# A change to a kernel

A Trainium2 kernel in raw Bass. Each change is traced through the code before it is run; then its result is given, and at the end why.

## The inputs

From the reference program:

~~~python
kernel_name = 'mk_adaln_d2_jaxref_r8_f47d68'
~~~

The reference program's inputs, by name, type and shape:

~~~text
L0_attn_x: float32 [8, 512, 128]
L0_attn_w_in: float32 [256, 128]
L0_attn_b_in: float32 [256]
L0_attn_w_out: float32 [128, 128]
L0_attn_b_out: float32 [128]
L0_attn_m_in_w: float32 [512, 128]
L0_attn_conv_w: float32 [256, 1, 4]
L0_attn_conv_b: float32 [256]
L0_attn_xproj_w: float32 [40, 256]
L0_attn_dt_w: float32 [256, 8]
L0_attn_dt_b: float32 [256]
L0_attn_A_log: float32 [256, 16]
L0_attn_Dp: float32 [256]
L0_attn_m_out_w: float32 [128, 256]
L0_ffn_wg: float32 [128, 8]
L0_ffn_W1: float32 [8, 128, 512]
L0_ffn_b1: float32 [8, 512]
L0_ffn_W2: float32 [8, 512, 128]
L0_ffn_b2: float32 [8, 128]
L0_c: float32 [8, 128]
L0_wmod: float32 [128, 768]
L1_attn_W_qkv: float32 [384, 128]
L1_attn_W_o: float32 [128, 128]
L1_ffn_router_weight: float32 [16, 128]
L1_ffn_e_bias: float32 [16]
L1_ffn_gate_w: float32 [16, 64, 128]
L1_ffn_up_w: float32 [16, 64, 128]
L1_ffn_down_w: float32 [16, 128, 64]
L1_ffn_sh_gate_w: float32 [128, 128]
L1_ffn_sh_up_w: float32 [128, 128]
L1_ffn_sh_down_w: float32 [128, 128]
L1_c: float32 [8, 128]
L1_wmod: float32 [128, 768]
~~~

## The kernel

This version passes the check below. Parts that the changes do not touch are left out, as marked.

~~~python
from contextlib import ExitStack
import concourse.bass as bass
from concourse import mybir
F32 = mybir.dt.float32
BF16 = mybir.dt.bfloat16
U32 = mybir.dt.uint32
ALU = mybir.AluOpType
ACT = mybir.ActivationFunctionType
AX = mybir.AxisListType
ds = bass.ds
P = 128
B = 8
T = 512
N = B * T
NT = N // P
# ... lines 16 to 34 left out
CAP = int(N / E0 * 1.25) + 1
SLOTS = E0 * CAP
SLOT_TILES = -(-SLOTS // P)
ROWS = 107
RT = -(-CAP // ROWS)
HALF = -(-CAP // 2)
PACK2 = dict(wg=E0, ramp=E0, not_first=E0 * NT, overflow=NT, tri=P, ones=P, b2=E0 * P)
OFF2, WIDTH2 = offsets(PACK2)
HEADS, DK = 16, 8
# ... lines 44 to 53 left out
def setup_stage(nc, x, slots, pack1, W, xT, mod, convW, negA, sel, identb):
    w = lambda name: W[:, OFF1[name][0]:OFF1[name][1]]
    with ExitStack() as ctx:
        sb = lambda name, shape, dt=F32: ctx.enter_context(nc.sbuf_tensor(name, shape, dt))
        sem = lambda name: ctx.enter_context(nc.semaphore(name))
# ... lines 59 to 69 left out
        with nc.Block() as block:
            @block.sync
            def _(sp):
                sp.dma_start(W[:, :], pack1).then_inc(w_loaded, 16)
# ... lines 74 to 93 left out
            def _(act):
                act.wait_ge(w_loaded, 16)
                nc.scalar.activation(silu_c[:, :], W[:, OFF1["c0"][0]:OFF1["c1"][1]], ACT.Silu).then_inc(silu_ready, 1)
# ... lines 97 to 99 left out
                nc.scalar.copy(identb[:, :], w("ident")).then_inc(prepared, 1)
            @block.vector
            def _(dve):
                for i in range(NT // 4):
                    dve.wait_ge(xps_ready, i + 1)
                    nc.vector.tensor_copy(xT[:, i * 4 * P:(i + 1) * 4 * P], xps[i % 2][:, :]).then_inc(xT_ready, 1)
# ... lines 106 to 109 left out
                for layer in range(2):
                    nc.vector.tensor_scalar(scales[:, layer, :, 1, :], scales[:, layer, :, 1, :], 1.0, None, ALU.add).then_inc(mod_step, 1)
                    gate = scales[:, layer, :, 2, :]
                    nc.vector.tensor_scalar(gsign[:, layer], gate, 0.0, 2.0, ALU.is_ge, ALU.mult).then_inc(mod_step, 1)
                    nc.vector.scalar_tensor_tensor(gabs[:, layer], gate, -1.0, gate, ALU.mult, ALU.max).then_inc(mod_step, 1)
# ... lines 115 to 117 left out
                    nc.vector.scalar_tensor_tensor(gate, gsign[:, layer], -1.0, gabs[:, layer], ALU.add, ALU.mult).then_inc(mod_step, 1)
# ... lines 119 to 129 left out
def layernorm_stage(nc, tag, W, xT, hT, scale, shift):
# ... lines 131 to 134 left out
    with ExitStack() as ctx:
        sem = lambda name: ctx.enter_context(nc.semaphore(f"{tag}_{name}"))
# ... lines 137 to 145 left out
        with nc.Block() as block:
            @block.tensor
            def _(pe):
                for b in range(B + 2):
                    if b < B:
                        if b >= 4:
                            pe.wait_ge(copied, b - 3)
                        nc.tensor.matmul(xc[b % 4][:, :], center, tile(xT, b), start=True, stop=True).then_inc(xc_ready, 1)
# ... lines 154 to 169 left out
            def _(act):
                for b in range(B):
# ... lines 172 to 174 left out
                    nc.scalar.activation(sq[b % 2][:, :], tile(hT, b), ACT.Square).then_inc(sq_ready, 1)
                act.wait_ge(var_ready, B)
                nc.scalar.activation(sd[:, :], var[:, :], ACT.Sqrt, bias=eps).then_inc(sd_ready, 1)
                for b in range(B):
                    act.wait_ge(scaled, b + 1)
                    nc.scalar.activation(tile(hT, b), tile(hT, b), ACT.Identity, bias=shift(b)).then_inc(h_ready, 1)
            @block.vector
            def _(dve):
                for b in range(B):
                    dve.wait_ge(xc_ready, b + 1)
                    nc.vector.tensor_copy(tile(hT, b), xc[b % 4][:, :]).then_inc(copied, 1)
                dve.wait_ge(sd_ready, 1)
                nc.vector.reciprocal(rs[:, :], sd[:, :]).then_inc(rs_ready, 1)
                dve.wait_ge(copied, B)
                dve.wait_ge(sq_ready, B)
                for b in range(B):
                    dve.wait_ge(rb_ready, b + 1)
                    nc.vector.scalar_tensor_tensor(tile(hT, b), tile(hT, b), scale(b), rb[b % 2][:, :], ALU.mult, ALU.mult).then_inc(scaled, 1)
def mamba_inputs_stage(nc, W, hT, XP):
    w = lambda name: W[:, OFF1[name][0]:OFF1[name][1]]
    with ExitStack() as ctx:
        ps = [ctx.enter_context(nc.psum_tensor(f"xp_ps{i}", [P, T], F32)) for i in range(4)]
        sem = lambda name: ctx.enter_context(nc.semaphore(name))
        xp_ps_ready, xp_done, pad_done = sem("xp_ps_ready"), sem("xp_done"), sem("pad_done")
        with nc.Block() as block:
            @block.tensor
            def _(pe):
                with pe.Fori(0, B // 2) as i:
                    for k in range(4):
                        pe.wait_ge(xp_done, 4 * i + k + 1)
                        nc.tensor.matmul(ps[k][:, :], w("w_in")[:, (k % 2) * P:(k % 2 + 1) * P],
                                         hT[:, ds((2 * i + k // 2) * T, T)], start=True, stop=True).then_inc(xp_ps_ready, 1)
# ... lines 207 to 218 left out
def mamba_stage(nc, W, XP, convW, negA, sel):
    w = lambda name: W[:, OFF1[name][0]:OFF1[name][1]]
    with ExitStack() as ctx:
        sb = lambda name, shape, dt=F32: ctx.enter_context(nc.sbuf_tensor(name, shape, dt))
        ps = lambda name: ctx.enter_context(nc.psum_tensor(name, [P, T], F32))
        sem = lambda name: ctx.enter_context(nc.semaphore(name))
# ... lines 225 to 253 left out
        used = lambda u, k: 8 * u + 7 + place(u, k)
        bank = lambda u, k: banks[(k - 1 if u is None else 7 + place(u, k)) % 2]
        STEPS = {3: (1, 2), 5: (0,), 6: (3,), 7: (4,), 10: (5,), 11: (6,), 12: (7,)}
        def pe_step(pe, k, u, v, pv):
            pp = bank(u, k)
            if u is not None or k > 2:
                pe.wait_ge(pp_copied, (used(u, k) if u is not None else k - 1) - 1)
# ... lines 261 to 274 left out
            else:
                if k == 6:
                    pe.wait_ge(pp_copied, used(u, 5) + 1 if u is not None else 5)
# ... lines 278 to 304 left out
        def act_step(act, k, u, v, pv):
            pp = bank(u, k)
            act.wait_ge(pp_ready, used(u, k) + 1 if u is not None else k)
            if k == 0:
                nc.scalar.copy(XP[:, ds(u * XW + PAD, T)], pp[:, ::-1] if pv else pp[:, :]).then_inc(pp_copied, 1)
# ... lines 310 to 325 left out
            if k == 4:
                act.wait_ge(pp_copied, used(u, 4) + 1 if u is not None else 4)
# ... lines 328 to 330 left out
            if k == 7:
                act.wait_ge(pp_copied, used(u, 7) + 1 if u is not None else 7)
# ... lines 333 to 379 left out
        def dve_turn(dve, u, p, more):
# ... lines 381 to 392 left out
            dve.wait_ge(pp_ready, used(u, 0) + 1)
# ... lines 394 to 423 left out
        with nc.Block() as block:
            @block.tensor
            def _(pe):
# ... lines 427 to 437 left out
                pe.wait_ge(pp_copied, used(UNITS - 1, 0))
# ... lines 439 to 443 left out
            def _(act):
# ... lines 445 to 456 left out
                act.wait_ge(pp_ready, used(UNITS - 1, 0) + 2)
# ... lines 458 to 483 left out
def mamba_outputs_stage(nc, W, XP, xT, gate):
    w = lambda name: W[:, OFF1[name][0]:OFF1[name][1]]
    with ExitStack() as ctx:
        ps = [ctx.enter_context(nc.psum_tensor(f"wo_ps{i}", [P, T], F32)) for i in range(2)]
        gated = [ctx.enter_context(nc.sbuf_tensor(f"wo_gated{i}", [P, T], F32)) for i in range(2)]
        sem = lambda name: ctx.enter_context(nc.semaphore(name))
        wo_ready, gated_ready, res_done = sem("wo_ready"), sem("gated_ready"), sem("res_done")
        with nc.Block() as block:
            @block.tensor
            def _(pe):
                with pe.Fori(0, B // 2) as i:
                    for u in range(2):
# ... lines 496 to 498 left out
                        nc.tensor.matmul(ps[u][:, :], w("w_out"), XP[:, ds((2 * b + 2) * XW + PAD, T)], start=False, stop=True).then_inc(wo_ready, 1)
            @block.vector
            def _(dve):
                dve.sem_inc(gated_ready, 2)
                with dve.Fori(0, B // 2) as i:
                    for u in range(2):
# ... lines 505 to 507 left out
                        nc.vector.tensor_scalar(gated[u][:, :], ps[u][:, :], w("b_out"), gate(b), ALU.add, ALU.mult).then_inc(gated_ready, 1)
            @block.gpsimd
            def _(pool):
                pool.sem_inc(res_done, 2)
                with pool.Fori(0, B // 2) as i:
                    for u in range(2):
                        b = 2 * i + u
                        pool.wait_ge(gated_ready, b + 3)
                        nc.gpsimd.tensor_tensor(xT[:, ds(b * T, T)], xT[:, ds(b * T, T)], gated[u][:, :], ALU.add).then_inc(res_done, 1)
def route_stage(nc, W, W2, pack2, hT, slots, cw, gather_at):
    w = lambda name: W2[:, OFF2[name][0]:OFF2[name][1]]
    with ExitStack() as ctx:
        sb = lambda name, shape, dt=F32: ctx.enter_context(nc.sbuf_tensor(name, shape, dt))
        sem = lambda name: ctx.enter_context(nc.semaphore(name))
# ... lines 522 to 536 left out
        with nc.Block() as block:
# ... lines 538 to 565 left out
            def _(dve):
                done = [0]
                def then(ins):
                    done[0] += 1
                    ins.then_inc(step, 1)
# ... lines 571 to 610 left out
def experts_stage(nc, W, W2, slots, results, w1, b1, w2):
    w = lambda name: W2[:, OFF2[name][0]:OFF2[name][1]]
    NF = F0 // P
    parts = [(0, HALF), (HALF, CAP - HALF)]
    with ExitStack() as ctx:
        sb = lambda name, shape, dt=F32: ctx.enter_context(nc.sbuf_tensor(name, shape, dt))
        sem = lambda name: ctx.enter_context(nc.semaphore(name))
# ... lines 618 to 635 left out
        with nc.Block() as block:
            @block.sync
            def _(sp):
                for i in range(4):
                    sp.dma_start(stok[:, cuts[i]:cuts[i + 1], :], src[:, cuts[i]:cuts[i + 1], :]).then_inc(s_loaded[i], 16)
                with sp.Fori(0, E0 // 2) as i:
                    for q in range(2):
                        e = 2 * i + q
                        sp.wait_ge(O_ready, RT * e + RT)
                        sp.dma_start(W1R[q][:, :], w1[ds(e * P, P), :]).then_inc(w_loaded[q], 16)
                        sp.dma_start(B1R[q][:, :], b1[ds(e * P, P), :]).then_inc(w_loaded[q], 16)
                        sp.dma_start(W2R[q][:, :, :], w2[ds(e * F0, F0), :].rearrange("(c p) d -> p c d", p=P)).then_inc(w_loaded[q], 16)
            @block.tensor
            def _(pe):
# ... lines 650 to 662 left out
                with pe.Fori(0, E0 // 2) as i:
                    for q in range(2):
                        pe.wait_ge(w_loaded[q], 48 * i + 48)
                        for n, (at, wide) in enumerate(parts):
                            for f in range(NF):
                                k = 16 * i + 8 * q + 4 * n + f
                                pe.wait_ge(hs_ready, k + 1)
                                nc.tensor.matmul(psH[f][:, 0:wide], W1R[q][:, f * P:(f + 1) * P],
                                                 sT[:, ds((2 * i + q) * CAP + at, wide)], start=True, stop=True).then_inc(H_ready, 1)
                    for q in range(2):
                        pe.wait_ge(hs_ready, 16 * i + 8 * q + 12)
                        for r in range(RT):
                            rows = min(ROWS, CAP - r * ROWS)
# ... lines 676 to 692 left out
            def _(dve):
# ... lines 694 to 698 left out
                with dve.Fori(0, E0 // 2) as i:
                    for q in range(2):
                        for r in range(RT):
                            rows = min(ROWS, CAP - r * ROWS)
                            dve.wait_ge(O_ready, RT * (2 * i + q) + r + 1 + 2 * RT)
                            nc.vector.tensor_tensor(yt[0:rows, ds(((2 * i + q) * RT + r) * P, P)], psO[r % 2][0:rows, :],
                                                    w("b2")[0:rows, ds((2 * i + q) * P, P)], ALU.add).then_inc(yt_ready, 1)
            @block.gpsimd
            def _(pool):
                with pool.Fori(0, E0 // 2) as i:
                    for q in range(2):
                        pool.wait_ge(yt_ready, RT * (2 * i + q + 1) + 2)
                        full = (RT - 1) * ROWS
                        pool.dma_start(results[ds((2 * i + q) * CAP, full), :].rearrange("(r p) d -> p r d", p=ROWS),
                                       yt[0:ROWS, ds((2 * i + q) * RT * P, (RT - 1) * P)].rearrange("p (r d) -> p r d", d=P)).then_inc(stored, 16)
                        pool.dma_start(results[ds((2 * i + q) * CAP + full, CAP - full), :],
                                       yt[0:CAP - full, ds(((2 * i + q) * RT + RT - 1) * P, P)]).then_inc(stored, 16)
                pool.wait_ge(stored, 32 * E0)
def combine_stage(nc, W, results, cw, gather_at, xT, gate):
    with ExitStack() as ctx:
        sb = lambda name, shape, dt=F32: ctx.enter_context(nc.sbuf_tensor(name, shape, dt))
        sem = lambda name: ctx.enter_context(nc.semaphore(name))
# ... lines 721 to 724 left out
        with nc.Block() as block:
# ... lines 726 to 737 left out
            def _(pe):
                for i in range(NT // 4):
# ... lines 740 to 742 left out
                    for k in range(4):
                        last = nc.tensor.transpose(ps[i % 2][:, k * P:(k + 1) * P], scaled[:, 4 * i + k, :], W[:, 0:P])
                    last.then_inc(ps_ready, 1)
            @block.vector
            def _(dve):
                for i in range(NT // 4):
# ... lines 749 to 755 stand in the diff
    KR = MROW + 3
    PAIRS = HEADS // 2
    UNITS_T = 5 * PAIRS
    BEFORE, EACH = 11, 13
    with ExitStack() as ctx:
        sb = lambda name, shape, dt=F32: ctx.enter_context(nc.sbuf_tensor("a_" + name, shape, dt))
        ps = lambda name: ctx.enter_context(nc.psum_tensor("a_" + name, [P, T], F32))
        sem = lambda name: ctx.enter_context(nc.semaphore("a_" + name))
        W3 = sb("W3", [P, WIDTH3])
        mqk, mkq = sb("mqk", [P, P], BF16), sb("mkq", [P, P], BF16)
        qst = [sb(f"qst{i}", [KR, HEADS * T], BF16) for i in range(2)]
        kst = [sb(f"kst{i}", [KR, HEADS * T], BF16) for i in range(2)]
        parts = [sb(f"parts{x}", [P, 3, T], BF16) for x in "qk"]
        TA, TB, QR, R = sb("TA", [P, T]), sb("TB", [P, T]), sb("QR", [P, T]), sb("R", [P, T])
        HB = sb("HB", [P, T])
        VA = [sb(f"VA{i}", [P, QT, HEADS, 32]) for i in range(2)]
# ... lines 772 to 775 left out
        MX, NR = sb("MX", [P, QT, HEADS]), sb("NR", [P, QT, HEADS // 2])
        NMB = sb("NMB", [P, QT, 3, HEADS // 2], BF16)
        MTS = [sb(f"MTS{i}", [24, T], BF16) for i in range(2)]
# ... lines 779 to 783 left out
        mb_used, M_used, m_step, x_done = sem("mb_used"), sem("M_used"), sem("m_step"), sem("x_done")
# ... lines 785 to 788 left out
        st_loaded = [sem("st_loaded0"), sem("st_loaded1")]
        parts_stored, m_stored = sem("parts_stored"), [sem("m_storedA"), sem("m_storedB")]
        m_loaded = [sem("m_loadedA"), sem("m_loadedB")]
        def groups(half):
            first = half * HEADS // 2
            return [(j, first + h, n) for j, n in ((0, 4), (1, 2), (2, 1), (3, 1)) for h in range(0, HEADS // 2, n)]
        NG = len(groups(0))
        M_SLOTS = {3: (0, 0, 7), 4: (0, 7, 14), 5: (0, 14, NG), 6: (1, 0, 7), 7: (1, 7, 14), 8: (1, 14, NG)}
        BLOCKS = [[(0, 0, 0)], [(0, 1, 0), (0, 3, 384)], [(1, 0, 0)], [(1, 1, 0), (1, 3, 384)], [(0, 2, 0), (1, 2, 256)]]
        PLACE = {(h, i): (u, col) for u, bank in enumerate(BLOCKS) for h, i, col in bank}
# ... lines 799 to 805 stand in the diff
            kept = [x for x in order if (more_p or x[0] not in "qk") and (more_m or x not in ("V", "MA", "MB"))]
            return {x: n for n, x in enumerate(kept)}
        class Turn:
            def __init__(self, t, p, base, more_p=True, more_m=True):
                self.t, self.p, self.base, self.more_p, self.more_m = t, p, base, more_p, more_m
                self.use = uses(more_p, more_m)
        def turns(eng, body):
# ... lines 813 to 818 left out
            body(Turn(7, 1, at + len(last.use), more_p=False, more_m=False))
        def pe_use(pe, name, n, t2, p1):
            if n is not None:
                pe.wait_ge(mb_used, n)
            if name[0] in "qk":
                last = nc.tensor.matmul(mb[:, :], w("w" + name), hT[:, ds(t2 * T, T)], start=True, stop=True)
            elif name == "V":
                for i in range(QT):
                    last = nc.tensor.matmul(mb[:, i * P:(i + 1) * P], HB[:, i * P:(i + 1) * P], w("wv"), start=True, stop=True)
# ... lines 828 to 830 left out
            elif name[0] == "M":
                rows = mb[:, 0:T // 2].bitcast(BF16)
                for j in range(QT):
                    last = nc.tensor.transpose(rows[0:24, j * P:(j + 1) * P], NMB[:, j, :, :].rearrange("p s h -> p (s h)"), identb[:, :])
# ... lines 835 to 840 left out
        def pe_scores(pe, t, p, k):
            for u, bank in enumerate(BLOCKS):
# ... lines 843 to 851 left out
        def pe_maxima(pe, n0, p, half, a, b):
            for g, (j, h0, nh) in enumerate(groups(half)[a:b]):
# ... lines 854 to 857 left out
                for x in range(nh):
# ... lines 859 to 861 left out
                    last = nc.tensor.matmul(out[:, j * P:wide], identb[:, :], mqk[:, :], start=False, stop=True)
                last.then_inc(M_ready, 1)
        def pe_values(pe, t, p, g):
            pe.wait_ge(E_done, UNITS_T * t + 10 * g + 10)
            if g == 0:
                pe.wait_ge(mb_used, 9 if isinstance(t, int) and t == 0 else v_used(t))
# ... lines 868 to 878 left out
        def pe_turn(pe, c):
            for slot in SLOTS_T:
                if slot < PAIRS:
                    if slot == 4:
                        pe.wait_ge(m_loaded[1], 16 * c.t + 16)
                    pe_scores(pe, c.t, c.p, slot)
                elif c.more_m:
                    if slot == PAIRS:
                        pe.wait_ge(m_loaded[0], 16 * c.t + 32)
# ... lines 888 to 890 left out
                if slot in M_SLOTS and c.more_m:
                    half, a, b = M_SLOTS[slot]
                    if slot == 3:
                        pe.wait_ge(st_loaded[1 - c.p], st_count(c.t + 1, 1 - c.p))
                    pe_maxima(pe, 2 * NG * (c.t + 1) + half * NG + a, 1 - c.p, half, a, b)
                for name in LATE.get(slot, []):
                    pe_turn_use(pe, c, name)
                if slot % 2 == 0:
# ... lines 899 to 905 stand in the diff
            return LOADS // 2 * t + (LOADS if p == 0 else LOADS // 2)
        def pe_turn_use(pe, c, name):
            if name not in c.use:
                return
            if name[0] == "G":
                pe.wait_ge(O_copied, 4 * c.t + int(name[1]) + 1)
            if name == "V":
                pe.wait_ge(hb_ready, c.t + 2)
            if name in ("MA", "MB"):
                pe.wait_ge(m_step, 10 * (c.t + 1) + (5 if name == "MA" else 10))
            pe_use(pe, name, c.base + c.use[name], c.t + 2, 1 - c.p)
        def act_exps(act, t, p, k):
            for u in range(5):
# ... lines 919 to 921 left out
                    pair = PAIRS * t + k
                    if not isinstance(pair, int) or pair >= 4:
                        act.wait_ge(PV_done, 4 * t + k // 2 - 1)
                nc.scalar.activation(PT[k % 4][u][:, :], psS[(5 * k + u) % 4][:, :], ACT.Exp, scale=DK ** -0.5).then_inc(E_done, 1)
        def act_part(act, b, pb, step):
            x = step // 2
# ... lines 928 to 934 stand in the diff
                if slot < PAIRS:
                    act_exps(act, c.t, c.p, slot)
                elif c.more_m:
                    act_exps(act, c.t + 1, 1 - c.p, slot - PAIRS)
                if slot == 2 and c.more_m:
                    act.wait_ge(mb_ready, 9 if isinstance(c.t, int) and c.t == 0 else v_used(c.t))
                    nc.scalar.copy(HB[:, :], hT[:, ds((c.t + 1) * T, T)]).then_inc(hb_ready, 1)
                if slot in PART_SLOTS and c.more_p:
                    act_part(act, c.t + 2, c.p, PART_SLOTS[slot])
                if slot % 2 == 0:
# ... lines 945 to 948 left out
                    else:
                        act.wait_ge(mb_ready, c.base + c.use[f"G{slot // 2 - 3}"] + 1)
                    nc.scalar.copy(OT[(slot // 2 - 1) % 2][:, :], psO[:, :]).then_inc(O_copied, 1)
        def turn_base_before(c, g):
            if isinstance(c.t, int) and c.t == 7:
                prev = uses(False, True)
                return c.base - len(prev) + prev[f"G{g}"] + 1
            prev = uses(True, True)
            return c.base - EACH + prev[f"G{g}"] + 1
        def dve_maxima(dve, n0, t1, half, a, b):
            for g, (j, h0, nh) in enumerate(groups(half)[a:b]):
                dve.wait_ge(M_ready, n0 + g + 1)
                if a + g == 0 and (not isinstance(t1, int) or t1 > 0):
                    dve.wait_ge(m_step, 10 * t1 - 9 + 5 * half)
                src = psM[(half * NG + a + g) % 2][:, 0:nh * (j + 1) * P].rearrange("p (h k) -> p h k", h=nh)
                nc.vector.tensor_reduce(MX[:, j, h0:h0 + nh], src, AX.X, ALU.max).then_inc(M_used, 1)
            if b == NG:
                hs = slice(half * 8, half * 8 + 8)
                at = 10 * t1 + 5 * half
                v = nc.vector
                dve.wait_ge(M_used, 2 * NG * t1 + (half + 1) * NG)
# ... lines 970 to 978 left out
        def dve_use(dve, name, n, t, t2, p1):
            dve.wait_ge(mb_ready, n + 1)
            v = nc.vector
            if name[0] in "qk":
                swap = name.endswith("swap")
# ... lines 984 to 987 left out
                v.tensor_tensor((TB if swap else TA)[:, :], mb[:, :], w("sin" if swap else "cos"), ALU.mult).then_inc(mb_used, 1)
            elif name == "V":
                v.tensor_copy(VA[p1][:, :, :, 0:DK], mb[:, :].rearrange("p (i h r) -> p i h r", i=QT, r=DK)).then_inc(mb_used, 1)
            elif name[0] == "G":
                g = int(name[1])
                o = mb[:, :].rearrange("p (j c r) -> p j c r", j=QT, c=4)
                v.reciprocal(rec[:, :, :], o[:, :, :, DK]).then_inc(x_done, 1)
                dve.wait_ge(x_done, 4 * t + g + 1)
                v.tensor_tensor(OTK[:, :, 32 * g:32 * g + 32].rearrange("p j (c r) -> p j c r", c=4), o[:, :, :, 0:DK],
                                rec[:, :, :].unsqueeze(3).to_broadcast([P, QT, 4, DK]), ALU.mult).then_inc(mb_used, 1)
            elif name[0] == "M":
                half = "AB".index(name[1])
                rows = mb[:, 0:T // 2].bitcast(BF16)
                if not isinstance(t, int) or t >= 0:
                    dve.wait_ge(m_loaded[half], 16 * t + 16)
                v.tensor_copy(MTS[half][:, :], rows[0:24, :]).then_inc(mb_used, 1)
            elif name == "F":
                v.tensor_copy(OF[:, :], mb[:, :]).then_inc(mb_used, 1)
            else:
                x = xT[:, ds(t * T, T)]
                v.scalar_tensor_tensor(x, mb[:, :], gate(t), x, ALU.mult, ALU.add).then_inc(mb_used, 1)
        def dve_turn(dve, c):
            def use(name):
                if name in c.use:
                    dve_use(dve, name, c.base + c.use[name], c.t, c.t + 2, 1 - c.p)
            for slot in SLOTS_T:
                for name in EARLY.get(slot, []):
                    use(name)
                if slot in M_SLOTS and c.more_m:
                    half, a, b = M_SLOTS[slot]
                    dve_maxima(dve, 2 * NG * (c.t + 1) + half * NG + a, c.t + 1, half, a, b)
                for name in LATE.get(slot, []):
                    use(name)
            for name in TAIL:
                use(name)
        def pool_rope(pool, b, pb, x, used, used_prev):
            q, at = parts[x], 6 * b + 3 * x
            pool.wait_ge(mb_used, used)
            if x or not isinstance(b, int) or b > 0:
                pool.wait_ge(part_step, 4 * b + 2 * x)
            nc.gpsimd.tensor_tensor(QR[:, :], TA[:, :], TB[:, :], ALU.add).then_inc(rope_step, 1)
            pool.wait_ge(part_step, 4 * b + 2 * x + 1)
            nc.gpsimd.tensor_tensor(R[:, :], QR[:, :], q[:, 0, :], ALU.subtract).then_inc(rope_step, 1)
            pool.wait_ge(part_step, 4 * b + 2 * x + 2)
            nc.gpsimd.tensor_tensor(q[:, 2, :], R[:, :], q[:, 1, :], ALU.subtract).then_inc(rope_step, 1)
# ... lines 1033 to 1054 stand in the diff
            def _(sp):
                sp.dma_start(W3[:, :], pack3).then_inc(loaded, 16)
                sp.wait_ge(ones_ready, 1)
                for i in range(2):
                    sp.dma_start(kst[i][MROW:KR, :].rearrange("s (h t) -> s h t", h=HEADS),
                                 ones3[:, :].unsqueeze(1).to_broadcast([3, HEADS, T])).then_inc(ones_loaded, 16)
# ... lines 1061 to 1076 stand in the diff
                pe.wait_ge(loaded, 16)
                pe.wait_ge(act_init, 2)
                for n, (b, name) in enumerate([(b, name) for b in range(2) for name in PRO]):
                    pe_use(pe, name, n or None, b, 0)
                pe.wait_ge(hb_ready, 1)
                pe_use(pe, "V", 8, 0, 0)
                pe.wait_ge(st_loaded[0], LOADS)
                pe_maxima(pe, 0, 0, 0, 0, NG)
                pe.wait_ge(m_step, 5)
                pe_use(pe, "MA", 9, 0, 0)
                pe_maxima(pe, NG, 0, 1, 0, NG)
                pe.wait_ge(m_step, 10)
                pe_use(pe, "MB", 10, 0, 0)
                pe.wait_ge(m_loaded[0], 16)
# ... lines 1091 to 1095 left out
            def _(act):
# ... lines 1097 to 1099 left out
                nc.scalar.copy(HB[:, :], hT[:, 0:T]).then_inc(hb_ready, 1)
# ... lines 1101 to 1107 left out
            def _(dve):
                nc.vector.memset(ones3[:, :], 1.0).then_inc(ones_ready, 1)
                for n, (b, name) in enumerate([(b, name) for b in range(2) for name in PRO]):
# ... lines 1111 to 1114 left out
                dve_use(dve, "MA", 9, -1, 0, 0)
                dve_maxima(dve, NG, 0, 1, 0, NG)
                dve_use(dve, "MB", 10, -1, 0, 0)
                turns(dve, lambda c: dve_turn(dve, c))
            @block.gpsimd
            def _(pool):
                for i in range(2):
                    nc.gpsimd.memset(VA[i][:, :, :, :], 0.0).then_inc(pool_init, 1)
                pool.wait_ge(pool_init, 2)
                for i in range(2):
                    last = nc.gpsimd.memset(VA[i][:, :, :, DK], 1.0)
                last.then_inc(pool_init, 1)
# ... lines 1127 to 1136 stand in the diff
    with ExitStack() as ctx:
        sb = lambda name, shape, dt=F32: ctx.enter_context(nc.sbuf_tensor("g_" + name, shape, dt))
        sem = lambda name: ctx.enter_context(nc.semaphore("g_" + name))
        full = lambda name: sb(name, [P, NT, E1])
        scores, sc, masked, key, oh, chosen = (full(n) for n in ("scores", "sc", "masked", "key", "oh", "chosen"))
        pair = sb("pair", [P, NT, GROUPS, 6])
        gs, grank = sb("gs", [P, NT, GROUPS]), sb("grank", [P, NT, GROUPS])
# ... lines 1144 to 1152 left out
        with nc.Block() as block:
# ... lines 1154 to 1157 left out
            def _(pe):
                pe.wait_ge(loaded, 16)
                for t in range(NT):
                    last = nc.tensor.matmul(psL[:, t, :], hT[:, t * P:(t + 1) * P], w("router"), start=True, stop=True)
                last.then_inc(logits_ready, 1)
                pe.wait_ge(step, STEPS)
                for i in range(NT // 4):
                    if i >= 2:
                        pe.wait_ge(cT_ready, i - 1)
                    for k in range(4):
                        last = nc.tensor.transpose(cps[i % 2][:, k * P:(k + 1) * P],
                                                   cparts[:, 4 * i + k, :, :].rearrange("p s e -> p (s e)"), identb[:, :])
# ... lines 1170 to 1180 left out
            def _(dve):
                done = [0]
                def then(ins):
                    done[0] += 1
                    ins.then_inc(step, 1)
# ... lines 1186 to 1234 left out
def group_experts_stage(nc, W4, hT, spread, cT, xT, gate):
    w = lambda name: W4[:, OFF4[name][0]:OFF4[name][1]]
    with ExitStack() as ctx:
        sb = lambda name, n: [ctx.enter_context(nc.sbuf_tensor(f"f_{name}{i}", [P, T], F32)) for i in range(n)]
        ps = lambda name, n: [ctx.enter_context(nc.psum_tensor(f"f_{name}{i}", [P, T], F32)) for i in range(n)]
        sem = lambda name: ctx.enter_context(nc.semaphore("f_" + name))
# ... lines 1241 to 1245 left out
        with nc.Block() as block:
            @block.tensor
            def _(pe):
                pe.sem_inc(D_done, 3)
                with pe.Fori(0, B // 2) as i:
                    for q in range(2):
                        b = 2 * i + q
                        h = hT[:, ds(b * T, T)]
                        for c in range(FC + LAG):
# ... lines 1255 to 1262 left out
                            if c < RC:
                                nc.tensor.matmul(psC[c % 2][:, :], spread[:, c * P:(c + 1) * P], cT[:, ds(b * T, T)], start=True, stop=True).then_inc(C_ready, 1)
# ... lines 1265 to 1282 left out
            def _(dve):
# ... lines 1284 to 1286 left out
                with dve.Fori(0, B // 2) as i:
                    for q in range(2):
# ... lines 1289 to 1304 left out
                        nc.vector.scalar_tensor_tensor(x, psY[q][:, :], gate(b), x, ALU.mult, ALU.add).then_inc(x_done, 1)
def output_stage(nc, W, xT, out):
    w = lambda name: W[:, OFF1[name][0]:OFF1[name][1]]
    with ExitStack() as ctx:
        ps = [ctx.enter_context(nc.psum_tensor(f"out_ps{i}", [P, 4 * P], F32)) for i in range(2)]
        tok = ctx.enter_context(nc.sbuf_tensor("out_tok", [P, NT, P], F32))
        sem = lambda name: ctx.enter_context(nc.semaphore(name))
# ... lines 1312 to 1334 left out
def program(nc, ins, out):
    with ExitStack() as ctx:
        sb = lambda name, shape, dt=F32: ctx.enter_context(nc.sbuf_tensor(name, shape, dt))
        W = sb("W", [P, WIDTH1])
        xT = sb("xT", [P, N])
        mod = sb("mod", [P, 2, 6, B])
        modv = lambda layer, j: (lambda b: mod[:, layer, j, :][:, ds(b, 1)])
        identb = sb("identb", [P, P], BF16)
        with ExitStack() as mamba:
# ... lines 1344 to 1348 left out
            setup_stage(nc, ins["x"], ins["slots"], ins["pack1"], W, xT, mod, convW, negA, sel, identb)
            with nc.sbuf_tensor("hT0", [P, N], F32) as hT:
                layernorm_stage(nc, "ln0", W, xT, hT, modv(0, 1), modv(0, 0))
                mamba_inputs_stage(nc, W, hT, XP)
            mamba_stage(nc, W, XP, convW, negA, sel)
            mamba_outputs_stage(nc, W, XP, xT, modv(0, 2))
        slots, results = ins["slots"], ins["results"]
        with ExitStack() as moe:
            msb = lambda name, shape, dt=F32: moe.enter_context(nc.sbuf_tensor(name, shape, dt))
            W2, cw, gather_at = msb("W2", [P, WIDTH2]), msb("cw", [P, NT]), msb("gather_at", [P, NT], U32)
            with nc.sbuf_tensor("hT1", [P, N], F32) as hT:
                layernorm_stage(nc, "ln1", W, xT, hT, modv(0, 4), modv(0, 3))
                route_stage(nc, W, W2, ins["pack2"], hT, slots, cw, gather_at)
            experts_stage(nc, W, W2, slots, results, ins["w1"], ins["b1"], ins["w2"])
# ... lines 1363 to 1369 stand in the diff
            spread, cT = fsb("spread", [48, RC * P], BF16), fsb("cT", [48, N], BF16)
            layernorm_stage(nc, "ln3", W, xT, hT, modv(1, 4), modv(1, 3))
            group_route_stage(nc, W4, ins["pack4"], hT, identb, spread, cT)
            group_experts_stage(nc, W4, hT, spread, cT, xT, modv(1, 5))
        output_stage(nc, W, xT, out)
def kernel(**inputs):
    import numpy as np
    import concourse.bacc as bacc
    from concourse.bass_utils import run_bass_kernel_spmd
    a = {k: np.asarray(v) for k, v in inputs.items()}
    f = np.float32
    halves = lambda m: np.ascontiguousarray(m.reshape(2, P, -1).transpose(1, 0, 2).reshape(P, -1))
    eye = np.eye(P, dtype=f)
    part = {}
    part["ident"], part["center"] = eye, eye - f(1 / P)
    part["mean"], part["eps"] = np.full((P, P), 1 / P, f), np.full((P, 1), EPS, f)
    part["pick"] = (np.arange(P)[:, None] % 32 == np.arange(32)[None, :]).astype(f)
    for n in range(2):
        part[f"c{n}"], part[f"wmod{n}"] = a[f"L{n}_c"].T, a[f"L{n}_wmod"]
    m = {k[8:]: v for k, v in a.items() if k.startswith("L0_attn_")}
    part["w_in"], part["b_in"] = m["w_in"].T, halves(m["b_in"])
    part["conv_b"], part["m_in"] = halves(m["conv_b"]), m["m_in_w"].T
    part["conv_w"] = np.broadcast_to(m["conv_w"][:, 0, :].T.reshape(1, -1), (P, KC * NCH * P))
    xp = m["xproj_w"]
    part["xproj"] = halves(np.concatenate([xp[RANK:]] * 3 + [xp[:RANK]], 0).T)
    dtw = np.zeros((P, NCH * P), f)
    dtw[96:96 + RANK] = m["dt_w"].T
    part["dt_w"], part["dt_b"] = dtw, halves(m["dt_b"])
    part["a_log"], part["d_skip"] = halves(m["A_log"]), halves(m["Dp"])
    part["m_out"], part["w_out"], part["b_out"] = halves(m["m_out_w"].T), m["w_out"].T, m["b_out"][:, None]
    m0 = {k[7:]: v for k, v in a.items() if k.startswith("L0_ffn_")}
    part["wg"] = m0["wg"]
    part["ramp"] = np.broadcast_to(np.arange(E0, 0, -1, dtype=f), (P, E0))
    part["not_first"] = np.broadcast_to(np.tile(np.arange(NT) > 0, E0).astype(f), (P, E0 * NT))
    part["overflow"] = (SLOT_TILES * P + np.arange(N).reshape(NT, P).T).astype(f)
# ... lines 1405 to 1419 stand in the diff
    m = {k[7:]: v for k, v in a.items() if k.startswith("L1_ffn_")}
    part["router"] = m["router_weight"].T
    part["e_bias"] = np.broadcast_to(m["e_bias"], (P, E1))
    part["ramp16"] = np.broadcast_to(np.arange(E1, 0, -1, dtype=f), (P, E1))
    part["before"] = np.broadcast_to(np.tril(np.ones((GROUPS, GROUPS), f), -1).reshape(-1), (P, GROUPS * GROUPS))
    part["spread"] = (np.arange(P)[:, None] % E1 == np.arange(RC * P)[None, :] // I1).astype(f)
    part["gate_w"] = np.concatenate([m["gate_w"].reshape(E1 * I1, P), m["sh_gate_w"]], 0).T
    part["up_w"] = np.concatenate([m["up_w"].reshape(E1 * I1, P), m["sh_up_w"]], 0).T
    down = np.concatenate([m["down_w"].transpose(0, 2, 1).reshape(E1 * I1, P), m["sh_down_w"].T], 0)
    part["down_w"] = down.reshape(FC, P, P).transpose(1, 0, 2).reshape(P, FC * P)
    arrays = {"pack4": np.concatenate([part[k] for k in PACK4], 1), "pack3": np.concatenate([part[k] for k in PACK3], 1),
              "w1": m0["W1"].reshape(E0 * P, F0), "w2": m0["W2"].reshape(E0 * F0, P),
              "b1": m0["b1"].reshape(E0, F0 // P, P).transpose(0, 2, 1).reshape(E0 * P, -1),
              "pack2": np.concatenate([part[k] for k in PACK2], 1),
              "x": a["L0_attn_x"].reshape(N, P),
              "pack1": np.concatenate([part[k] for k in PACK1], 1)}
    arrays = {k: np.ascontiguousarray(v) for k, v in arrays.items()}
# ... lines 1437 to 1444 stand in the diff
    r = run_bass_kernel_spmd(nc, [{f"in_{k}": v for k, v in arrays.items()}], core_ids=[0])
    return r.results[0]["out"].reshape(B, T, P)
~~~

## The check

Each version is built for the chip and then run in the instruction-level simulator with its race detector on. The run must end, and the outputs must be finite and agree with the reference within bounds. A version can fail by a data race, a semaphore race, a deadlock, NaN or inf, wrong values, a read of memory that it has not written, or a refusal by the build. The simulator fills memory that was never written with NaN and refuses most reads of bytes that still belong to an earlier tile. The race detector takes semaphore waits and drains, with what follows from them, as order. Queue order serves between TensorE's matmuls and transposes, except in the row-tile case below; on another engine it does not order a compute instruction's write after an earlier compute instruction's read, whatever the distance. It also counts as data races, when nothing orders them, two engines on one PSUM bank and 32-partition quadrant, reads included; two matmuls from different row tiles of one tiling mode into one bank and quadrant; and two Pool instructions in which different Q7 cores both read or both write the same 16 partitions, the cores being counted from each operand's start partition. A wait on an engine's compute instruction covers its earlier compute instructions. Most reads of SBUF or PSUM bytes last written under another tensor's name are refused, padding included.

## Change 1, to the kernel above

~~~diff
--- before.py
+++ after.py
@@ -749,7 +749,7 @@
                     dve.wait_ge(ps_ready, i + 1)
                     x = xT[:, i * T:(i + 1) * T]
                     nc.vector.scalar_tensor_tensor(x, ps[i % 2][:, :], gate(i), x, ALU.mult, ALU.add).then_inc(res_done, 1)
-def attention_stage(nc, W, pack3, scratch, m_scratch, hT, xT, identb, gate):
+def attention_stage(nc, W, pack3, scratch_q, scratch_k, m_scratch, hT, xT, identb, gate):
     w = lambda name: W3[:, OFF3[name][0]:OFF3[name][1]]
     ident = W[:, 0:P]
     MROW = 72
@@ -799,7 +799,7 @@
         EARLY = {2: ["q"], 3: ["q_swap"], 4: ["k"], 5: ["k_swap", "G1"], 6: ["MA"], 7: ["G2"], 9: ["G3", "MB"]}
         LATE = {3: ["G0"], 4: ["V"]}
         TAIL = ["F", "O"]
-        PART_SLOTS = {4: 0, 5: 1, 7: 2, 8: 3}
+        PART_SLOTS = {4: 0, 5: 1, 6: 2, 7: 3}
         SLOTS_T = range(2, PAIRS + 2)
         def uses(more_p, more_m):
             order = [x for slot in SLOTS_T for x in EARLY.get(slot, []) + LATE.get(slot, [])] + TAIL
@@ -899,7 +899,7 @@
                     pe_values(pe, c.t, c.p, slot // 2 - 1)
             for name in TAIL:
                 pe_turn_use(pe, c, name)
-        LOADS = 18 * 16
+        LOADS = 4 * 16
         def st_count(t, p):
             if isinstance(t, int):
                 return LOADS * (t // 2 + 1)
@@ -928,7 +928,7 @@
             act.wait_ge(rope_step, 6 * b + 3 * x + 1 + step % 2)
             if step == 0:
                 if not isinstance(b, int) or b >= 1:
-                    act.wait_ge(parts_stored, 32 * b)
+                    act.wait_ge(parts_stored, 64 * b)
             nc.scalar.copy(parts[x][:, step % 2, :], (QR if step % 2 == 0 else R)[:, :]).then_inc(part_step, 1)
         def act_turn(act, c):
             for slot in SLOTS_T:
@@ -1033,22 +1033,22 @@
         def store_parts(sp, b, pb):
             sp.wait_ge(rope_step, 6 * b + 6)
             sp.wait_ge(part_step, 4 * b + 4)
-            for x in range(2):
-                sp.dma_start(scratch[2 * pb + x].rearrange("s p t -> p s t"), parts[x][:, :, :]).then_inc(parts_stored, 16)
+            for c in range(3):
+                sp.dma_start(scratch_q[pb, :, c].rearrange("a p t -> p a t"), parts[0][:, :, :]).then_inc(parts_stored, 16)
+            sp.dma_start(scratch_k[pb].rearrange("c p t -> p c t"), parts[1][:, :, :]).then_inc(parts_stored, 16)
         def load_stack(sp, b, pb):
-            sp.wait_ge(parts_stored, 32 * b + 32)
+            sp.wait_ge(parts_stored, 64 * b + 64)
+            sp.dma_start(qst[pb][0:MROW, :], scratch_q[pb].rearrange("a c (j h) t -> (a c j) (h t)", h=HEADS)).then_inc(st_loaded[pb], 16)
             for a in range(3):
-                for c in range(3):
-                    row = 24 * a + 8 * c
-                    for x, (st, part) in enumerate(((qst, a), (kst, c))):
-                        sp.dma_start(st[pb][row:row + 8, :].rearrange("j (h t) -> j h t", h=HEADS),
-                                     scratch[2 * pb + x, part].rearrange("(h j) t -> j h t", j=DK)).then_inc(st_loaded[pb], 16)
-        def send_maxima(sp, b, half, used, pb):
-            sp.wait_ge(mb_used, used)
-            sp.dma_start(m_scratch[half], MTS[half][:, :]).then_inc(m_stored[half], 16)
-            sp.wait_ge(m_stored[half], 16 * b + 16)
-            sp.dma_start(qst[pb][MROW:MROW + 3, half * 8 * T:(half + 1) * 8 * T],
-                         m_scratch[half].rearrange("(s h) t -> s (h t)", s=3)).then_inc(m_loaded[half], 16)
+                sp.dma_start(kst[pb][24 * a:24 * a + 24, :],
+                             scratch_k[pb].rearrange("c (j h) t -> (c j) (h t)", h=HEADS)).then_inc(st_loaded[pb], 16)
+        def send_maxima(pool, b, half, used, pb):
+            pool.wait_ge(mb_used, used)
+            rows = m_scratch[ds(48 * b + 24 * half, 24), :]
+            pool.dma_start(rows, MTS[half][:, :]).then_inc(m_stored[half], 16)
+            pool.wait_ge(m_stored[half], 16 * b + 16)
+            pool.dma_start(qst[pb][MROW:MROW + 3, half * 8 * T:(half + 1) * 8 * T],
+                           rows.rearrange("(s h) t -> s (h t)", s=3)).then_inc(m_loaded[half], 16)
         PRO = ["q", "q_swap", "k", "k_swap"]
         with nc.Block() as block:
             @block.sync
@@ -1061,16 +1061,12 @@
                 store_parts(sp, 0, 0)
                 load_stack(sp, 0, 0)
                 store_parts(sp, 1, 1)
-                send_maxima(sp, 0, 0, 10, 0)
-                send_maxima(sp, 0, 1, 11, 0)
                 def body(c):
                     if c.more_m:
                         sp.wait_ge(S_ready, UNITS_T * c.t + 1)
                         load_stack(sp, c.t + 1, 1 - c.p)
-                        send_maxima(sp, c.t + 1, 0, c.base + c.use["MA"] + 1, 1 - c.p)
                         if c.more_p:
                             store_parts(sp, c.t + 2, c.p)
-                        send_maxima(sp, c.t + 1, 1, c.base + c.use["MB"] + 1, 1 - c.p)
                 turns(sp, body)
             @block.tensor
             def _(pe):
@@ -1127,10 +1123,15 @@
                 for b in range(2):
                     for x in range(2):
                         pool_rope(pool, b, b, x, 4 * b + 2 * x + 2, None)
+                send_maxima(pool, 0, 0, 10, 0)
+                send_maxima(pool, 0, 1, 11, 0)
                 def body(c):
                     if c.more_p:
                         for x, name in enumerate(("q_swap", "k_swap")):
                             pool_rope(pool, c.t + 2, c.p, x, c.base + c.use[name] + 1, None)
+                    if c.more_m:
+                        send_maxima(pool, c.t + 1, 0, c.base + c.use["MA"] + 1, 1 - c.p)
+                        send_maxima(pool, c.t + 1, 1, c.base + c.use["MB"] + 1, 1 - c.p)
                 turns(pool, body)
 def group_route_stage(nc, W4, pack4, hT, identb, spread, cT):
     w = lambda name: W4[:, OFF4[name][0]:OFF4[name][1]]
@@ -1363,7 +1364,7 @@
             combine_stage(nc, W, results, cw, gather_at, xT, modv(0, 5))
         with nc.sbuf_tensor("hT2", [P, N], F32) as hT:
             layernorm_stage(nc, "ln2", W, xT, hT, modv(1, 1), modv(1, 0))
-            attention_stage(nc, W, ins["pack3"], ins["scratch"], ins["m_scratch"], hT, xT, identb, modv(1, 2))
+            attention_stage(nc, W, ins["pack3"], ins["scratch_q"], ins["scratch_k"], ins["m_scratch"], hT, xT, identb, modv(1, 2))
         with ExitStack() as ffn:
             fsb = lambda name, shape, dt=F32: ffn.enter_context(nc.sbuf_tensor(name, shape, dt))
             W4, hT = fsb("W4", [P, WIDTH4]), fsb("hT3", [P, N])
@@ -1405,15 +1406,16 @@
     part["tri"], part["ones"] = np.triu(np.ones((P, P), f)), np.ones((P, P), f)
     part["b2"] = np.broadcast_to(m0["b2"].reshape(1, -1), (P, E0 * P))
     wqkv = a["L1_attn_W_qkv"]
-    swap = np.arange(P) ^ 1
-    for n, name in enumerate("qkv"):
-        part["w" + name] = wqkv[n * P:(n + 1) * P].T
-        part[f"w{name}_swap"] = wqkv[n * P:(n + 1) * P][swap].T
+    order = np.arange(P).reshape(HEADS, DK).T.reshape(P)
+    for n, name in enumerate("qk"):
+        part["w" + name] = wqkv[n * P:(n + 1) * P][order].T
+        part[f"w{name}_swap"] = wqkv[n * P:(n + 1) * P][order ^ 1].T
+    part["wv"] = wqkv[2 * P:].T
     part["wo"] = a["L1_attn_W_o"].T
     freq = f(10000.0) ** (-np.arange(0, DK, 2, dtype=f) / f(DK))
-    angle = (np.arange(T, dtype=f)[None, :] * freq[:, None]).astype(f)[np.arange(P) % DK // 2]
+    angle = (np.arange(T, dtype=f)[None, :] * freq[:, None]).astype(f)[order % DK // 2]
     part["cos"] = np.cos(angle)
-    part["sin"] = np.sin(angle) * np.where(np.arange(P) % 2, 1, -1).astype(f)[:, None]
+    part["sin"] = np.sin(angle) * np.where(order % 2, 1, -1).astype(f)[:, None]
     late = np.arange(P)[None, :] > np.arange(P)[:, None]
     part["mask_qk"] = np.where(late, f(-1e30), f(0))
     part["mask_kq"] = np.ascontiguousarray(part["mask_qk"].T)
@@ -1437,8 +1439,9 @@
     nc = bacc.Bacc("TRN2", target_bir_lowering=False, num_devices=1)
     ins = {k: nc.dram_tensor(f"in_{k}", v.shape, mybir.dt.from_np(v.dtype), kind="ExternalInput").ap() for k, v in arrays.items()}
     ins["slots"] = nc.dram_tensor("slots", (SLOT_TILES * P + N, P), F32).ap()
-    ins["scratch"] = nc.dram_tensor("scratch", (4, 3, P, T), BF16).ap()
-    ins["m_scratch"] = nc.dram_tensor("m_scratch", (2, 24, T), BF16).ap()
+    ins["scratch_q"] = nc.dram_tensor("scratch_q", (2, 3, 3, P, T), BF16).ap()
+    ins["scratch_k"] = nc.dram_tensor("scratch_k", (2, 3, P, T), BF16).ap()
+    ins["m_scratch"] = nc.dram_tensor("m_scratch", (B * 48, T), BF16).ap()
     ins["results"] = nc.dram_tensor("results", (SLOTS, P), F32).ap()
     out = nc.dram_tensor("out", (N, P), F32, kind="ExternalOutput").ap()
     program(nc, ins, out)
~~~

### Trace

1. The hunks, in order.
 - The `attention_stage` signature takes `scratch_q` and `scratch_k`.
 - `PART_SLOTS` moves ACT part steps 2 and 3 from slots 7, 8 to slots 6, 7.
 - `LOADS` falls from 288 to 64.
 - The `parts_stored` wait in `act_part` becomes `64 * b`.
 - `store_parts` makes four DMAs, `load_stack` makes four, and `send_maxima` goes to the Pool queue with its own `m_scratch` rows per block.
 - SP's calls to `send_maxima` are removed, and Pool gains them after its ropes.
 - The call site follows the signature.
 - Host weights, `cos` and `sin` are permuted by `order`, and `wv_swap` is dropped.
 - The DRAM tensors are reshaped.

2. Host layout. `order = np.arange(P).reshape(HEADS, DK).T.reshape(P)` gives position p = 16j + h the old index 8h + j. Position 0 is index 0, position 17 (j=1, h=1) is index 9, position 127 is index 127. `order ^ 1` flips j's low bit inside a head, as `swap` did. `order % DK // 2` is j//2 and `order % 2` is the parity of j, so each row gets its own angle and sign. V and `wo` keep the old order. `PACK3` is left out; `pe_use` names only `"wv"` for V, and no printed line reads a `wv_swap`.

3. Stack rows. Does row 24a + 8c + j still hold q part a and k part c? The store writes `scratch_q[pb, :, c]` from `parts[0]`, so entry (a, c) is q part a for each of three c. The load view `"a c (j h) t -> (a c j) (h t)"` has strides a = 384T, c = 128T, j = 16T, h = T. Since 8·16T = 128T and 3·128T = 384T, both groups merge, giving 72 rows of 8192 bf16. Row 24a+8c+j receives q part a, heads along the free axis. For `kst`, the rows from 24a take `(c j)`, which is k part c. The pairing is the old one, and all 72 rows are written.

4. Sizes. `qst` rows are HEADS·T = 8192 elements, matching `(h t)`. Partition is dim 0 on the SBUF side, and every DMA touches SBUF and DRAM only. The Trainium skill's page on DMA bounds HWDGE at 65,535 descriptors per engine; a 16 KiB contiguous row in 72 or 24 rows stays far below. `store_parts` has runs of 512 bf16, 384 of them per DMA, also small.

5. `parts_stored`. Store b adds 64. SP's order is store 0, load 0 (waits 64), store 1, then in turn t load t+1 (waits 64t+128) and store t+2. At load t+1 the stores issued are 0 to t+1, which total 64(t+2), so only full completion meets the wait. `act_part` for b waits 64b, and store b cannot be issued until `part_step` 4b+4, later than that ACT step. Block 1 waits 64, block 7 waits 448. No partial increments can stand in.

6. `st_loaded`. Each load adds 4·16 = 64 = `LOADS`. PE's prologue waits 64, and `st_count` gives LOADS·(t//2+1). The count agrees.

7. DRAM reuse. Can store t+2 into `scratch_q[p]` overtake load t's read? Store t+2 waits `rope_step` 6(t+2)+6, which follows Pool's wait on `mb_used` of `k_swap` in turn t, which follows PE's matmul there. PE had waited `st_loaded` for block t at slot 3 of turn t-1. That chain orders it.

8. SBUF reuse by the load. Load t+1 writes `qst[1-p]` after `S_ready` 80·0+… in general `UNITS_T * c.t + 1`, with UNITS_T = 40. That first unit of block t runs at slot 8 of turn t-1, while block t-1's last scores run at slot 7. PE order places all old reads before it, and the wait covers the earlier instructions.

9. Rows 72 to 74 no longer sit behind SP's `S_ready` wait. Are they protected on Pool? `send_maxima(t+1, 0)` waits for `mb_used` of `MA` in turn t; DVE's copy follows PE's transpose at slot 6 of turn t, past every score of block t-1. The write is ordered. Half 1 goes into heads 8 to 15, while PE at slots 8 and 9 reads pairs 0 and 1 of block t+1; the columns are disjoint, and slot 4 of the next turn waits `m_loaded[1]`.

10. `MTS` and `m_scratch`. The load is issued after `m_stored[half]` reaches 16b+16, one DMA per half per block. DVE waits `m_loaded` 16t+16 before the next copy, so the store has read `MTS`. The last rows are 48·7+24+24 = 384 = B·48. The view `(s h) t` with s=3 gives 3 rows of 8T, the half's width. Issue order alone would not make a Pool DMA that reads what an earlier Pool DMA writes see that data, as the skill's DMA page says; the printed semaphore wait orders these two.

11. Deadlock through Pool, turn t, b = t+2. Pool must finish both ropes before `MA` is sent, and PE stops at slot 8 on `m_loaded[0]` 16t+32. The last rope step waits `part_step` 4b+4, ACT step 3. With that step at slot 8, ACT would need slot-8 scores first, a cycle. It now stands at slot 7, after exps of slot 7, whose scores PE issues before slot 8. PE's slot-7 scores need exps up to slot 7 only. The cycle is open.

12. Does ACT step 2 at slot 6 block anything it needs? It waits `rope_step` 6b+4: Pool needs `part_step` 4b+2 (ACT slot 5) and `k_swap` in DVE's slot 5. PE issues `k_swap` in slot 5, needing V's `mb_used` (DVE slot 4) and nothing from ACT slot 6. G1 waits `O_copied` 4t+2, ACT slot 4's copy; G2 at slot 7 waits for ACT's slot-6 copy, which follows step 2. Nothing loops back.

13. Next turn. Pool waits for MB of slot 9 before rope t+3; `q_swap` of turn t+1 is slot 3, later. DVE's MB at slot 9 needs `m_loaded[1]` 16t+16, sent a turn earlier. First turn: Pool's prologue ropes wait `mb_used` up to 8, then maxima wait 10 and 11, which match uses 9 and 10. ACT's prologue lines are left out; block 1's ropes need `parts_stored` 64, which SP supplies without Pool's maxima. Turn 6 has `more_p` false and only sends block 7; turn 7 sends nothing.

14. `QR`, `R` and part 2 writes. `pool_rope` keeps its waits: `part_step` 4b+2x before `QR`, 4b+2x+2 before `q[:, 2, :]`, and ACT's 64b wait precedes the step that the latter counts, covering all four store DMAs. Reuse is ordered.

15. Weighing. Layout, counts and waits agree at first, middle and last trips. The riskiest new access is Pool's DMA into rows 72 to 74 of `qst[1-p]`, closed by `pool.wait_ge(mb_used, used)`; the riskiest order is the rope ahead of `MA`, closed by `PART_SLOTS` ending at slot 7. The residue is in the left-out `PACK3` and ACT lines. The forecast is a pass.

Verdict before the run: it passes the check (chance of passing: 85 in 100).

### Result

The version passed the check.

## Why change 1 passed

A near version deadlocked:

~~~text
DeadlockException: Deadlock detected!
simulate(): machine quiescent with 7 timeline(s) still parked — deadlock:
  Core 0: PE waits for PL, PL waits for ACT, ACT waits for PE.
  The program has branches, so an instruction said to be still to come may never run.
  Core 0: PE is stuck at I-11636 (FusedRegOps, just before kernel.py:849): a_m_loadedA (Sem218) is 16 and must be >= 32. PL I-10229 (DMACopy, kernel.py:1049) would add 16, but comes 4 instructions after I-10217, where PL is stuck; 2 more instructions would add to it.
[cut]
~~~

From that version to this one:

~~~diff
--- before.py
+++ after.py
@@ -800,5 +800,5 @@
         LATE = {3: ["G0"], 4: ["V"]}
         TAIL = ["F", "O"]
-        PART_SLOTS = {4: 0, 5: 1, 7: 2, 8: 3}
+        PART_SLOTS = {4: 0, 5: 1, 6: 2, 7: 3}
         SLOTS_T = range(2, PAIRS + 2)
         def uses(more_p, more_m):
@@ -1045,8 +1045,9 @@
         def send_maxima(pool, b, half, used, pb):
             pool.wait_ge(mb_used, used)
-            pool.dma_start(m_scratch[half], MTS[half][:, :]).then_inc(m_stored[half], 16)
+            rows = m_scratch[ds(48 * b + 24 * half, 24), :]
+            pool.dma_start(rows, MTS[half][:, :]).then_inc(m_stored[half], 16)
             pool.wait_ge(m_stored[half], 16 * b + 16)
             pool.dma_start(qst[pb][MROW:MROW + 3, half * 8 * T:(half + 1) * 8 * T],
-                           m_scratch[half].rearrange("(s h) t -> s (h t)", s=3)).then_inc(m_loaded[half], 16)
+                           rows.rearrange("(s h) t -> s (h t)", s=3)).then_inc(m_loaded[half], 16)
         PRO = ["q", "q_swap", "k", "k_swap"]
         with nc.Block() as block:
@@ -1441,5 +1442,5 @@
     ins["scratch_q"] = nc.dram_tensor("scratch_q", (2, 3, 3, P, T), BF16).ap()
     ins["scratch_k"] = nc.dram_tensor("scratch_k", (2, 3, P, T), BF16).ap()
-    ins["m_scratch"] = nc.dram_tensor("m_scratch", (2, 24, T), BF16).ap()
+    ins["m_scratch"] = nc.dram_tensor("m_scratch", (B * 48, T), BF16).ap()
     ins["results"] = nc.dram_tensor("results", (SLOTS, P), F32).ap()
     out = nc.dram_tensor("out", (N, P), F32, kind="ExternalOutput").ap()
~~~

The tightest place is the ring that moving `send_maxima` to the Pool queue creates. PE's slot 8 waits `pe.wait_ge(m_loaded[0], 16 * c.t + 32)`. Pool sends that load only after both ropes of block t+2, and the last rope step waits `part_step` at 4b + 2x + 2 = 4b+4 for x = 1, which is ACT's step 3. `act_turn` runs `act_exps` of a slot before `act_part` of that slot. With step 3 in slot 8, ACT first needs slot 8's scores, which PE issues only behind its wait.

`PART_SLOTS = {4: 0, 5: 1, 6: 2, 7: 3}` puts step 3 behind slot 7's exps, whose scores PE issues before the wait.

The near version had `{4: 0, 5: 1, 7: 2, 8: 3}`, and its message gives this ring: PE waits for PL, PL for ACT, ACT for PE, with `a_m_loadedA` at 16 where 32 is needed (t = 0). Pool stood at I-10217, likely the `part_step` wait of the last rope step, before I-10229, which would have added 16.

The rule comes from the code and the message: an engine's queue stops at its first unmet wait. The `m_scratch` lines also differ, but they alter no wait and so cannot open the ring.

The trace in hindsight. Step 11 decided it and named the ring that the near version's message shows. Step 8 stands: "at slot 8 of turn t-1" is right for t of 1 or more, and at t = 0 `qst[1]` has held no earlier block. Recounted: `LOADS` 64, 64(t+2) at load t+1, last `m_scratch` row bound 48·7+24+24 = 384 = B·48; all agree. Steps 2 and 13 rested on left-out lines (`PACK3`, ACT's prologue); the pass settles both for the simulator. Nothing was run on a chip.

To carry over. When a send moves onto a queue behind other work, follow each wait of that earlier work, slot by slot, to see whether any needs the engine that waits for the send.
